# A change to a kernel

A Trainium2 kernel in raw Bass. Each change is traced through the code before it is run; then its result is given, and at the end why.

## The inputs

From the reference program:

~~~python
kernel_name = 'mk_gnn_preln_d4_gnn_r8_d6eeb2'
~~~

The reference program's inputs, by name, type and shape:

~~~text
x: float32 [1250, 512]
src: int32 [21250]
dst: int32 [21250]
edge_attr_128: float32 [21250, 128]
edge_weight: float32 [21250]
edge_weight1: float32 [21250, 1]
L0_gnn_W_self: float32 [512, 512]
L0_gnn_W_neigh: float32 [512, 512]
L0_gnn_bias: float32 [512]
L0_gnn_gamma: float32 [512]
L0_gnn_beta: float32 [512]
L1_gnn_W1: float32 [512, 256]
L1_gnn_b1: float32 [256]
L1_gnn_W2: float32 [256, 512]
L1_gnn_b2: float32 [512]
L2_gnn_W1: float32 [512, 640]
L2_gnn_b1: float32 [512]
L2_gnn_W2: float32 [512, 512]
L2_gnn_b2: float32 [512]
L2_gnn_W_ih: float32 [1536, 512]
L2_gnn_W_hh: float32 [1536, 512]
L2_gnn_b_ih: float32 [1536]
L2_gnn_b_hh: float32 [1536]
L2_gnn_gamma: float32 [512]
L2_gnn_beta: float32 [512]
L2_gnn_run_mean: float32 [512]
L2_gnn_run_var: float32 [512]
L3_gnn_W: float32 [512, 512]
L3_gnn_b: float32 [512]
~~~

## The kernel

This version passes the check below. Parts that the changes do not touch are left out, as marked.

~~~python
from contextlib import ExitStack
from itertools import islice
import concourse.bass as bass
from concourse import mybir
ACT = mybir.ActivationFunctionType
ALU = mybir.AluOpType
AX = mybir.AxisListType
F32 = mybir.dt.float32
F32R = mybir.dt.float32r
BF16 = mybir.dt.bfloat16
I32 = mybir.dt.int32
N = 1250
E = 21250
D = 512
HID = 256
NB = 10
ROW = 17
TR = 7
TE = TR * ROW
NW = 313
GW = [125, 125, 73]
GN = [125, 125, 63]
LB = 125
LT = 18
LCAP = LT * 128
SE = 125
# ... lines 27 to 32 stand in the diff
    def wait(self, *after):
        for t in after:
            if t is None:
                continue
            if isinstance(t, list):
                self.wait(*t)
                continue
            sem, value = t
            if self.seen.get(sem.name, 0) < value:
                self.seen[sem.name] = value
                self.ops.append(lambda e, sem=sem, value=value: e.wait_ge(sem, value))
    def do(self, fn, *after):
        self.wait(*after)
        self.n += 1
        self.ops.append(lambda e: fn(e).then_inc(self.sem, 1))
        return (self.sem, self.n)
    def quiet(self, fn, *after):
        self.wait(*after)
        self.ops.append(fn)
    def last(self):
        return (self.sem, self.n)
    def flag(self, cell, *after):
        self.wait(*after)
        def fn(e):
            self.reg = e.alloc_register("flag_" + self.sem.name)
            e.reg_load(self.reg, cell)
        self.ops.append(fn)
    def note(self):
        self.n += 1
        self.ops.append(lambda e: e.sem_inc(self.sem, 1))
        return (self.sem, self.n)
    def branch(self, fn):
# ... lines 65 to 67 left out
        self.ops.append(op)
# ... lines 69 to 71 left out
class Slot:
    def __init__(self, sem):
        self.sem, self.n = sem, 0
    def load(self, eng, out, in_, *after):
        eng.wait(*after)
        self.n += 16
        eng.ops.append(lambda e: e.dma_start(out, in_).then_inc(self.sem, 16))
        return (self.sem, self.n)
def rows(b):
    return 128 if b < NB - 1 else N - 128 * (NB - 1)
def got(e, sem, n):
    e.wait_ge(sem, n)
    e.sem_inc(sem, -n)
def chain_ops(e, sem, *fns):
    for fn in fns:
        fn(e).then_inc(sem, 1)
        got(e, sem, 1)
def weave(*gens):
    gens = list(gens)
    while gens:
        for g in list(gens):
            if next(g, gens) is gens:
                gens.remove(g)
# ... lines 95 to 100 stand in the diff
    BASE = 16512
    def sb(name, shape, dt, off):
        return nc.alloc_sbuf_tensor_at(name, shape, dt, offset=BASE + off)
    slots = {}
    def slot(name):
        if name not in slots:
            slots[name] = Slot(sem("d_" + name))
        return slots[name]
    pe, act, dve, pool, sp = (Engine(sem(n)) for n in ("s_pe", "s_act", "s_dve", "s_pool", "s_sp"))
    off = 0
    def const(name, shape, dt):
        nonlocal off
        size = 2 if dt == BF16 else 4
        for s in shape[1:]:
            size *= s
        t = sb(name, shape, dt, off)
        off += (size + 31) // 32 * 32
# ... lines 118 to 144 left out
    SUM = [const(f"sum{i}", [128, NB], F32) for i in range(2)]
# ... lines 146 to 164 left out
    P_X = 19552
    assert off <= P_X, off
    P_LO = P_X + 20480
    P_HI = P_LO + 51200
    P_Y = P_HI + 51200
# ... lines 170 to 200 left out
    HT = [[sb(f"ht{s}{p}", [128, 4, 128], F32R, P_H + 4096 + 4096 * s + 2048 * p) for p in range(2)] for s in range(2)]
# ... lines 202 to 215 left out
    AG = [[sb(f"ag{c}{p}", [128, 2, (512, 512, 256)[c]], F32R, P_Y + (0, 8192, 16384)[c] + (4096, 4096, 2048)[c] * p) for p in range(2)] for c in range(3)]
# ... lines 217 to 226 left out
    GRAW = sb("graw", [128, 2, 4, 384], F32, P_LO + 20480)
    EAR = [sb(f"ear{i}", [128, 6, 128], F32, P_LO + 40960 + 3072 * i) for i in range(3)]
    EA = [[sb(f"ea{i}{p}", [128, 2, 128], F32R, P_HI + 36864 + 1024 * (2 * i + p)) for p in range(2)] for i in range(4)]
    SH = [sb(f"sh{i}", [128, LB + 1, 6], F32R, (P_W, P_W + 3072, P_HI + 45056)[i]) for i in range(3)]
# ... lines 231 to 236 left out
    TT = [sb(f"tt{p}", [128, 4, 256], F32R, P_LO + 24576 + 4096 * p) for p in range(2)]
    DKS = sb("dks", [65, 1280], F32, P_HI + 20480)
    B2S = sb("b2s", [65, D], F32, P_HI + 25600)
    AGT = [sb("agt0", [128, 4, 1280], F32R, P_Y), sb("agt1", [128, 4, 1280], F32R, P_X)]
    DK = sb("dk", [65, 1280], F32R, P_GAM)
    B2K = sb("b2k", [65, D], F32R, P_WP + 1536)
    IO_S = sb("io_s", [128, LB + 1, 6], BF16, P_WP)
# ... lines 244 to 247 left out
    GW_ = [[sb("gw00", [128, 2, 4, 384], F32R, P_W), sb("gw01", [128, 2, 4, 384], F32R, P_W + 12288)],
# ... lines 249 to 263 left out
    imprecise = dict(allow_small_or_imprecise_dtypes=True)
    pool.do(lambda e: e.iota(TH[:, 0:NW], [[4, NW]], base=0, channel_multiplier=0, **imprecise))
    c_th = pool.do(lambda e: e.iota(TH[:, NW:], [[LB, 10]], base=0, channel_multiplier=0, **imprecise))
    for t in MV:
        pool.do(lambda e, t=t: e.memset(t[:, :, :], 1.0))
    c_nh = pool.do(lambda e: e.memset(NHALF[:, :], -0.5))
    for t in (ONE_B, ONE_F, DR):
        pool.do(lambda e, t=t: e.memset(t[:, :], 1.0))
# ... lines 272 to 279 left out
    c_io = pool.do(lambda e: e.iota(TBASE[:, :], [[LB, 10], [0, LT]], base=62, channel_multiplier=0, **imprecise))
# ... lines 281 to 298 left out
    t_st = [{} for _ in range(5)]
    t_ln = [{} for _ in range(5)]
# ... lines 301 to 309 left out
    def row_starts():
# ... lines 311 to 315 left out
        t_cmp.append(t)
# ... lines 317 to 331 left out
    t_h, t_tr, t_hth, t_htl, t_sg, t_sgm, t_s, t_gh, t_gl = ({} for _ in range(9))
    t_wh = [[None] * 4, [None] * 4]
    t_wl = [[None] * 4, [None] * 4]
    def wsplit(m, k):
        t_wh[m][k] = act.do(lambda e: e.activation(WSN[m][0][:, k, :], WRAW[m][:, k, :], ACT.Copy), l_w[m][k])
        t_wl[m][k] = dve.do(lambda e: e.tensor_tensor(WSN[m][1][:, k, :], WRAW[m][:, k, :], WSN[m][0][:, k, :].bitcast(F32), ALU.subtract), t_wh[m][k])
# ... lines 338 to 350 left out
    def ht_hi(l, b, ps, hi, *after):
        n = rows(b)
        src = ps.rearrange("p (k n) -> p k n", k=4)[:, :, :n]
        t_hth[l, b] = act.do(lambda e: e.activation(hi[:, :, :n], src, ACT.Copy), t_tr[l, b], *after)
    def ht_lo(l, b, ps, hi, lo, *after):
        n = rows(b)
        src = ps.rearrange("p (k n) -> p k n", k=4)[:, :, :n]
        t_htl[l, b] = dve.do(lambda e: e.tensor_tensor(lo[:, :, :n], src, hi[:, :, :n].bitcast(F32), ALU.subtract), t_hth[l, b], *after)
    def sg(b, m):
# ... lines 360 to 362 left out
        for x, (k, p, w) in enumerate(mm):
# ... lines 364 to 371 left out
    def g_hi(b):
        n = rows(b)
        t_gh[b] = act.do(lambda e: e.activation(G[0][:n, b, :], bank(4 + b % 2)[:n, :], ACT.Copy), t_sg[b])
# ... lines 375 to 378 left out
    def g_lo(b):
        n = rows(b)
        t_gl[b] = dve.do(lambda e: e.tensor_tensor(G[1][:n, b, :], bank(4 + b % 2)[:n, :], G[0][:n, b, :].bitcast(F32), ALU.subtract), t_gh[b])
# ... lines 382 to 395 left out
        fn = lambda e, i=i: e.matmul(bank(6)[:1, 8:18], ONE_B[:125, :], CMP[:125, i, NW:], start=(i == 0), stop=(i == NB - 1))
# ... lines 397 to 402 left out
    for g0, g1, n in ((0, 2, 125), (2, 3, GN[2])):
        t_idx = dve.do(lambda e, g0=g0, g1=g1, n=n: e.tensor_scalar(IDX[:n, g0:g1], bank(6)[:n, g0:g1], float(N - TR), 2.0 * ROW, ALU.min, ALU.mult), t_cnt)
# ... lines 405 to 408 left out
    for g in range(3):
        for t, src, lst, name in ((GI, io["ei"], l_gi, "gi"), (GF, io["ef"], l_gf, "gf")):
# ... lines 411 to 413 left out
            pool.ops.append(lambda e, g=g, t=t, src=src, s=s: e.indirect_dma_start(
# ... lines 415 to 419 left out
    for b in range(NB):
        h, r = divmod(b, 5)
        s_mi.n += 32
        def fn(e, b=b, h=h, r=r):
            v = e.value_load(OFFS[0:1, b:b + 1], min_val=0, max_val=E - LCAP)
            for a in range(2):
                e.dma_start(MI[LT * r:LT * (r + 1), h, a, :], io["sd"][a:a + 1, bass.ds(v, LCAP)].rearrange("a (j p) -> (a j) p", p=128)).then_inc(s_mi.sem, 16)
        sp.ops.append(fn)
# ... lines 428 to 432 left out
    def codes(g):
# ... lines 434 to 440 left out
        w = [act.do(lambda e, a=a: e.activation(tw[:n, a, :].rearrange("p (j c) -> p j c", c=ROW), GF[:n, g, :, ROW * a:ROW * (a + 1)], ACT.Copy),
                    l_gf[g], t_ct.get(g - 2), t_codes.get(g - 2)) for a in range(2)]
        a = dve.do(lambda e: e.tensor_scalar(v(dl), dst, WCOL[:n, g:g + 1], -1.5, ALU.subtract, ALU.add), l_gi[g], c_io)
# ... lines 444 to 467 left out
        t_cd.append(f)
        t_codes[g] = [f]
        t_pre[g] = [c, d, w]
    def codes_trans(g):
        n = GN[g]
        oc, rc, tw, ps = TMP[5], TMP[4], TWF[g % 2], bank(6 + g % 2)
        free = [t_cnt, t_offs, t_idx] if g == 0 else ([] if g == 1 else t_codes[0])
        for k, t in enumerate((oc[:n, g, :], rc[:n, g, :], tw[:n, 0, :], tw[:n, 1, :])):
            fn = lambda e, k=k, t=t: e.transpose(ps[:TE, 128 * k:128 * k + n], t, IDENT[:n, :n])
            if k < 3:
                pe.quiet(fn, t_pre[g], c_id, free)
            else:
                t_ct[g] = pe.do(fn)
    def codes_evac(g):
# ... lines 482 to 491 left out
        y = dve.do(lambda e: e.tensor_tensor(WR[:TE, :, :n], wps, WP[:TE, 0:2, cols], ALU.subtract), y)
# ... lines 493 to 495 left out
        y = dve.do(lambda e: e.tensor_tensor(WP[:TE, 4:6, cols], WR[:TE, :, :n], WP[:TE, 2:4, cols], ALU.subtract), y)
        yield
        t_codes[g].append(y)
# ... lines 499 to 511 left out
    def codes2_evac():
# ... lines 513 to 515 left out
        y = dve.do(lambda e: e.tensor_tensor(DLF[:, :], ps[:, 256:436], TBASE[:, :], ALU.subtract), t_c2["t"], c_io)
# ... lines 517 to 536 left out
    def degrees():
        for g in range(3):
            l = slot("degd").load(sp, degd[:, 0:4 * NW].rearrange("m (w l) -> w m l", l=4)[125 * g:125 * g + GN[g]], CDEG[:GN[g], g, :, :], t_cd)
        for m in range(2):
            slot("deg").load(sp, DR[NB * m:NB * m + 9, :], degd[m, 0:1152].rearrange("(b p) -> b p", p=128), l, c_ms)
            t_deg["l"] = slot("deg").load(sp, DR[NB * m + 9:NB * m + 10, 0:N - 1152], degd[m:m + 1, 1152:N])
# ... lines 543 to 546 left out
    def dinv1():
# ... lines 548 to 558 left out
        a = dve.do(lambda e: e.tensor_tensor(DTMP[:, :], DTMP[:, :], DMASK[:, :], ALU.subtract), a)
# ... lines 560 to 574 left out
    def onehots(i, k):
# ... lines 576 to 578 left out
        free = t_build.get(x - 4)
        need = t_codes[min(2, (w0 + nw - 1) // 125)]
        a = dve.do(lambda e: e.tensor_tensor(r[:TE, :, 0, :nw], IO_R[:TE, :, :nw], RC[:TE, sl].unsqueeze(1).to_broadcast([TE, 40, nw]), ALU.is_equal), free, need, c_io)
# ... lines 582 to 622 left out
        for m, (dst, after) in enumerate(((C[i % 2][:, :, :], [t_prw.get(i - 2)]),
                                          (AW[:, i, :, :], [t_sg[NB - 1], t_s[NB - 1], t_ms9] if i > 2 else [t_wl, t_wh]),
                                          (W1S[i % 2][:, :, :], [l_st.get(i - 2), t_cmp, t_cnt]))):
# ... lines 626 to 629 left out
    q_ld, q_oh, q_mm, q_ev, q_cs, q_sum, q_st, q_nx, q_v, q_dr, q_dt, q_ns, q_w, q_fx, q_gi, q_z, q_ts = (
        sem("q_" + n) for n in ("ld", "oh", "mm", "ev", "cs", "sum", "st", "nx", "v", "dr", "dt", "ns", "w", "fx", "gi", "z", "ts"))
# ... lines 632 to 800 left out
    def w1_split():
        l_w1 = slot("w1raw").load(sp, W1RAW[:, :, :], io["L1_W1"].rearrange("(k p) o -> p k o", p=128), t_codes[2], t_c2["c"])
        t_w1.append(act.do(lambda e: e.activation(W1P[0][:, :, :], W1RAW[:, :, :], ACT.Copy), l_w1))
        t_w1.append(pool.do(lambda e: e.tensor_tensor(W1P[1][:, :, :], W1RAW[:, :, :], W1P[0][:, :, :].bitcast(F32), ALU.subtract), t_w1[0]))
# ... lines 805 to 830 left out
    t_pr, t_x1, t_xb, t_self, t_y, t_yh, t_yl, t_sq = ({} for _ in range(8))
# ... lines 832 to 874 left out
    def square(l, j):
        n = rows(j)
        t_sq[l, j] = act.do(lambda e: e.activation(JUNK2[:n, :], X[:n, j, :], ACT.Square, bias=NM[l - 1][:n, j:j + 1], accum_out=SQS[l - 1][:n, j:j + 1]), t_nm[l, j], t_w1, t_sq.get("last"))
        t_sq["last"] = t_sq[l, j]
# ... lines 879 to 903 left out
    def y_prod(j):
        n = rows(j)
        ps = bank(1)[:n, 0:HID]
        hi, lo = HT[j % 2]
        mm = [(k, a, w) for k in range(4) for a, w in ((0, 0), (0, 1), (1, 0))]
        for x, (k, a, w) in enumerate(mm):
# ... lines 910 to 917 left out
    def y_hi(j):
        n = rows(j)
        t_yh[j] = act.do(lambda e: e.activation(Y[0][:n, j, :], bank(1)[:n, 0:HID], ACT.Copy, scale=DINV[:n, j:j + 1]), t_y[j], t_deg["d"])
    def y_lo(j):
        n = rows(j)
        t_yl[j] = dve.do(lambda e: e.scalar_tensor_tensor(Y[1][:n, j, :], bank(1)[:n, 0:HID], DINV[:n, j:j + 1], Y[0][:n, j, :].bitcast(F32), ALU.mult, ALU.subtract), t_yh[j])
        yield
    def lo_part(l, b, ps, hi, lo, *after):
        ht_lo(l, b, ps, hi, lo, *after)
# ... lines 927 to 936 left out
    for s, batches in enumerate(quarters):
# ... lines 938 to 951 left out
        if q == 0 and i >= 2:
            other.append(l0_sum(i - 2))
        if q == 1 and i >= 2:
            other.append(rstd(1, i - 2))
        if q == 1 and i >= 1:
            add_beta(i - 1)
        if q == 2 and i >= 2:
            other.append(l0_norm(i - 2))
        if q == 2 and i >= 3:
            other.append(lo2(i - 3))
        if q == 3 and i >= 2:
            other.append(rstd(2, i - 2))
# ... lines 964 to 966 left out
        if q == 0 and i >= 4:
            other.append(y_lo(i - 4))
# ... lines 969 to 975 left out
    t_p1, t_xf, t_xh, t_xl, t_p2, t_agh, t_agl, t_w2, t_t2, t_ss, t_x2, t_hadd, t_p, t_pb = ({} for _ in range(14))
    built = [t_build[max(t_build)], t_ev[max(t_ev)]]
    EARLY = 7
    def a_hi(d):
        t_ah[d] = act.do(lambda e: e.activation(AHI[:, d, :, :], AW[:, d, :, :], ACT.Copy), t_self[d], t_all[d], t_ms9, t_prw[NB - 2 if d == NB - 2 else NB - 1])
    def a_lo(d, eng):
        t_al[d] = eng.do(lambda e: e.tensor_tensor(ALO[:, d, :, :], AW[:, d, :, :], AHI[:, d, :, :].bitcast(F32), ALU.subtract), t_ah[d])
# ... lines 983 to 985 left out
    def prod1(d, q0, q1):
        n = rows(d)
        ps = bank(2 + d // 2)[:n, HID * (d % 2):HID * (d % 2 + 1)]
        for q, a, w in [(q, 0, w) for q in range(q0, q1) for w in range(2)] + [(q, 1, 0) for q in range(q0, q1)]:
            kk = rows(q)
            first, end = d % 2 == 0 and q == a == w == 0, d % 2 == 1 and q == NB - 1 and a == 1
            fn = lambda e, q=q, a=a, w=w, kk=kk, first=first, end=end: e.matmul(ps, (AHI, ALO)[a][:kk, d, q, :n], Y[w][:kk, q, :], start=first, stop=end)
# ... lines 993 to 997 left out
    def conv1(d):
# ... lines 999 to 1005 left out
        t_xh[d] = act.do(lambda e: e.activation(X1S[0][:n, d, :], XF[i][:n, :], ACT.Copy), t, l_st[8], l_st[9], built)
        t_xl[d] = dve.do(lambda e: e.tensor_tensor(X1S[1][:n, d, :], XF[i][:n, :], X1S[0][:n, d, :].bitcast(F32), ALU.subtract), t_xh[d])
# ... lines 1008 to 1082 left out
    t_pk = dve.do(lambda e: e.tensor_tensor(PK[:, 12:16], PV[:, 28:32], PK[:, 12:16], ALU.subtract), t)
    t_w2p = [act.do(lambda e: e.activation(W2P[0][:, :, :], W2RAW[:, :, :], ACT.Copy), l_w2, t_y[8], t_y[9])]
    t_w2p.append(pool.do(lambda e: e.tensor_tensor(W2P[1][:, :, :], W2RAW[:, :, :], W2P[0][:, :, :].bitcast(F32), ALU.subtract), t_w2p[0]))
# ... lines 1086 to 1092 left out
    def prod2(c, f, q):
# ... lines 1094 to 1096 left out
        for x, (a, w) in enumerate(((0, 0), (1, 0), (0, 1))):
# ... lines 1098 to 1107 left out
    def p2_parts(c):
        hi, lo = AG[c]
        if c < 2:
            return [(f, hi[:, f, :], lo[:, f, :], p2_bank(c, f)) for f in range(2)]
        return [(1, hi[:, :, :], lo[:, :, :], bank(1).rearrange("p (f n) -> p f n", f=2))]
    def p2_hi(c):
        for f, h, _, ps in p2_parts(c):
            t_agh[c, f] = act.do(lambda e, h=h, ps=ps: e.activation(h, ps, ACT.Copy), t_p2[c, f], t_p1[9])
    def p2_lo(c):
        for f, h, l, ps in p2_parts(c):
            t_agl[c, f] = dve.do(lambda e, h=h, l=l, ps=ps: e.tensor_tensor(l, ps, h.bitcast(F32), ALU.subtract), t_agh[c, f], t_p1[9])
            yield
    def w2prod(b):
# ... lines 1121 to 1125 left out
        for x, (f, a, w) in enumerate(mm):
# ... lines 1127 to 1132 left out
            else:
                t_w2[b] = pe.do(fn)
    def conv2(b):
        n = rows(b)
        t2 = T2[b]
        t_t2[b] = dve.do(lambda e: e.scalar_tensor_tensor(t2[:n, :], bank(4 + b % 2)[:n, :], DINV[:n, b:b + 1], B2R[:n, :], ALU.mult, ALU.add),
                         t_w2[b], l_b2, t_x1[9], t_xb[9], t_w2p, p2 if b > 3 else None)
# ... lines 1140 to 1162 left out
    pd = nc.dram_tensor("p_scratch", [N, D], F32).ap()
    xhd = nc.dram_tensor("xh_scratch", [N, D], F32).ap()
    l_pd, l_xh = {}, {}
    def relu3(b):
        n = rows(b)
        norm_relu(3, b, X[:n, b, :], RSTD3[:, b:b + 1], t_ln[3][b], t_x2[b], t_tr.get((3, b - 2)), t_hadd.get(b - 2), t_w2p, [t_x2[x] for x in range(4)], [t_ss[x] for x in range(4)])
        t_hadd[b] = pool.do(lambda e: e.tensor_tensor(X[:n, b, :], X[:n, b, :], H[b % 2][:n, :], ALU.add), t_h[3, b], t_x2[b])
        l_xh[b] = slot("xh").load(sp, xhd[128 * b:128 * b + n, :], X[:n, b, :], t_hadd[b])
    def trans3(b):
        ps = bank(b % 2)
        trans(3, b, ps, t_hth.get((3, b - 2)), t_htl.get((3, b - 2)), t_agl[2, 1] if b % 2 else t_agl[0, 1])
        ht_hi(3, b, ps, HTF[0][:, b], p2)
    def lo3(b):
        ht_lo(3, b, bank(b % 2), HTF[0][:, b], HTF[1][:, b], p2)
        yield
    def p_prod(b):
# ... lines 1179 to 1181 left out
        for x, (k, a, w) in enumerate(mm):
# ... lines 1183 to 1186 left out
        t_p[b] = pe.do(lambda e: e.matmul(ps, ONEK[:, :n], V1K[:, :], start=False, stop=True), t_v1)
        t_pb[b] = act.do(lambda e: e.activation(PB[b % 2][:n, :], ps, ACT.Copy), t_p[b], l_pd.get(b - 2), p2)
# ... lines 1189 to 1194 left out
    t_io = pool.do(lambda e: e.iota(IO_S[:, :, :], [[1, LB + 1], [0, 6]], base=-62, channel_multiplier=0, **imprecise), t_build[max(t_build)], t_oh[max(t_oh)])
# ... lines 1196 to 1203 left out
    p2 = []
# ... lines 1205 to 1218 left out
    p2.extend([t_p2[0, 1], t_p2[1, 1], t_p2[2, 1]])
# ... lines 1220 to 1223 left out
    def va_split(k):
        t_va[0].append(act.do(lambda e: e.activation(VA[0][:, k, :], VARAW[:, k, :], ACT.Copy), l_va, p2))
        t_va[1].append(pool.do(lambda e: e.tensor_tensor(VA[1][:, k, :], VARAW[:, k, :], VA[0][:, k, :].bitcast(F32), ALU.subtract), t_va[0][k]))
# ... lines 1227 to 1230 left out
    t_v1 = t_v1 + [act.do(lambda e: e.activation(V1K[:, :], V1S[:, :], ACT.Copy), l_v1, p2)]
    t_v1.append(dve.do(lambda e: e.tensor_tensor(V1K[32:33, :], V1S[32:33, :], V1K[32:33, :].bitcast(F32), ALU.subtract), t_v1[-1]))
    t_vb = [act.do(lambda e: e.activation(VB[0][:, :], VBRAW[:, :], ACT.Copy), l_vb, p2)]
    t_vb.append(pool.do(lambda e: e.tensor_tensor(VB[1][:, :], VBRAW[:, :], VB[0][:, :].bitcast(F32), ALU.subtract), t_vb[0]))
# ... lines 1235 to 1237 left out
    for p in range(2):
        t_pad = pool.do(lambda e, p=p: e.memset(HTF[p][:, NB - 1, :, N - 1152:].bitcast(F32), 0.0), p2)
    l_v2 = slot("v2raw").load(sp, V2RAW[:, :, :], io["L2_W2T"].rearrange("(k p) o -> p k o", p=128), t_va)
    for r in (0, 32, 64):
        l_k = [slot("dks").load(sp, DKS[r:r + 1, :N], degd[0:1, 0:N], p2),
               slot("b2s").load(sp, B2S[r:r + 1, :], io["L2_b2"].rearrange("(a n) -> a n", a=1), p2)]
    t_k, t_v2 = [], [[], []]
    def k_rows():
        t = pool.do(lambda e: e.memset(DK[:, :].bitcast(F32), 0.0), t_x2[0], t_x2[1], t_xf[9])
        yield
        for r in (0, 32, 64):
            a = dve.do(lambda e, r=r: e.tensor_copy(DK[r:r + 1, :N], DKS[r:r + 1, :N]), l_k, t)
# ... lines 1250 to 1252 left out
        t_k.append(dve.do(lambda e: e.tensor_tensor(DK[64:65, :N], DKS[64:65, :N], DK[64:65, :N].bitcast(F32), ALU.subtract), a))
        yield
        t_k.append(dve.do(lambda e: e.tensor_tensor(B2K[32:33, :], B2S[32:33, :], B2K[32:33, :].bitcast(F32), ALU.subtract), b))
        yield
    def v2_split(k):
        t_v2[0].append(act.do(lambda e: e.activation(V2[0][:, k, :], V2RAW[:, k, :], ACT.Copy), l_v2, t_k))
        t_v2[1].append(pool.do(lambda e: e.tensor_tensor(V2[1][:, k, :], V2RAW[:, k, :], V2[0][:, k, :].bitcast(F32), ALU.subtract), t_v2[0][k]))
    NU = NB * LT // 2
    UB = LT // 2
    t_ea, t_eal, t_z, t_zp, t_zh, t_zl, t_sc, t_s2, t_ts, t_tt, t_tth, t_ttl, t_ag, t_agth, t_agtl = ({} for _ in range(15))
    l_ea, l_zp = {}, {}
    def load_ea(c):
        b, i = divmod(6 * c, LT)
        s = slot(f"ear{c % 3}")
        sp.wait([t_eal.get(3 * (c - 3) + i) for i in range(3)], p2)
        s.n += 16
        def fn(e):
            v = e.value_load(OFFS[0:1, b:b + 1], min_val=0, max_val=E - LCAP)
            if i:
                v = v + 128 * i
# ... lines 1273 to 1289 stand in the diff
    def gather(u):
        i, before = zslot(u)
        s = slot(f"zp{i}")
        pool.wait(t_zl.get(before), l_pd[8], l_pd[9], t_c2["c"])
        op = dict(compute_op=ALU.add) if added(u) else {}
        if added(u):
            pool.wait(t_zp[u])
        for h in range(2):
            s.n += 16
            pool.ops.append(lambda e, h=h: e.indirect_dma_start(
                ZP[i][:, h, :], None, pd, bass.IndirectOffsetOnAxis(ap=SIDX[:, 2 * u + h:2 * u + h + 1], axis=0), **op).then_inc(s.sem, 16))
        l_zp[u] = (s.sem, s.n)
    def scatter_rows(g):
        t_s2[g] = dve.do(lambda e: e.tensor_tensor(SH[g % 3][:, :, :], IO_S[:, :, :], SDL[:, 6 * g:6 * g + 6].unsqueeze(1).to_broadcast([128, LB + 1, 6]), ALU.is_equal),
                         t_io, t_c2["c"], [t_sc.get(3 * (g - 3) + i) for i in range(3)], [t_x2[x] for x in (4, 5, 6)], p2)
        yield
    def zbank(u):
        return bank(2 * (u % 2), 2)
    def z_prod(u):
        for h in range(2):
            ps = bank(2 * (u % 2) + h)
            for x, (a, w) in enumerate(((0, 0), (0, 1), (1, 0))):
                fn = lambda e, a=a, w=w, x=x, h=h, ps=ps: e.matmul(ps, EA[u % 4][a][:, h, :], VB[w][:, :], start=(x == 0), stop=(x == 2))
                pe.wait((t_eal if a else t_ea)[u], t_vb, t_zp.get(u - 2), t_hth[3, 8], t_htl[3, 8], t_hth[3, 9], t_htl[3, 9], t_agl[1, 0], t_agl[1, 1])
                if (h, x) == (1, 2):
                    t_z[u] = pe.do(fn)
                else:
                    pe.quiet(fn)
    def z_add(u):
        z = ZP[zslot(u)[0]][:, :, :].rearrange("p h n -> p (h n)")
        if added(u):
            t_zp[u] = act.do(lambda e: e.activation(z, zbank(u), ACT.Copy), t_z[u], t_zl.get(zslot(u)[1]), t_tr[3, 8], t_tr[3, 9], t_hadd[8], t_hadd[9], t_vb, t_v1, t_ss[9])
        else:
            t_zp[u] = dve.do(lambda e: e.tensor_tensor(z, zbank(u), z, ALU.add), t_z[u], l_zp[u])
    def z_hi(k):
        u = order[k]
        t_zh[u] = act.do(lambda e: e.activation(ZSH[k % 3][:, :, :], ZP[zslot(u)[0]][:, :, :], ACT.Relu), t_zp[u], l_zp[u], t_sc.get(before(k, 3)), t_v2)
    def z_lo(k):
        u = order[k]
        t_zl[u] = dve.do(lambda e: e.scalar_tensor_tensor(ZSL[k % 2][:, :, :], ZP[zslot(u)[0]][:, :, :], 0.0, ZSH[k % 3][:, :, :].bitcast(F32), ALU.max, ALU.subtract),
                         t_zh[u], t_sc.get(before(k, 2)), t_p[9])
    def scatter(k):
        u = order[k]
        b = u // UB
        mates = [x for x in order if x // UB == b]
        ps = bank(4 + b % 2)[:LB, :]
        for h in range(2):
            t = 2 * u + h
            for p in range(2):
                z = (ZSH[k % 3], ZSL[k % 2])[p]
                first, end = u == mates[0] and h == p == 0, u == mates[-1] and h == p == 1
                fn = lambda e, h=h, t=t, z=z, first=first, end=end: e.matmul(ps, SH[t // 6 % 3][:, :LB, t % 6], z[:, h, :], start=first, stop=end)
                pe.wait(t_s2[t // 6], t_zh[u], t_zl[u] if p else None)
                if first:
                    pe.wait(t_tth.get(b - 2), t_ttl.get(b - 2), t_t2[8], t_t2[9])
                if h == p == 1:
                    t_sc[u] = pe.do(fn)
                else:
# ... lines 1348 to 1354 stand in the diff
        return bank(4 + b % 2).rearrange("p (k n) -> p k n", k=4)[:, :, :LB]
    def t_trans(b):
        ps = bank(4 + b % 2)
        for k in range(4):
            fn = lambda e, k=k: e.transpose(ps[:, 128 * k:128 * k + LB], TS[b % 2][:LB, 128 * k:128 * (k + 1)], IDENT[:LB, :LB])
            if k < 3:
                pe.quiet(fn, t_ts[b], l_tf[b])
            else:
                t_tt[b] = pe.do(fn)
    def tt_hi(b):
        hi = TT[0][:, :, LB * (b % 2):LB * (b % 2 + 1)]
        t_tth[b] = act.do(lambda e: e.activation(hi, tview(b), ACT.Copy), t_tt[b], t_ag.get(b // 2 - 1), t_tpad)
    def tt_lo(b):
        hi, lo = (TT[p][:, :, LB * (b % 2):LB * (b % 2 + 1)] for p in range(2))
        t_ttl[b] = dve.do(lambda e: e.tensor_tensor(lo, tview(b), hi.bitcast(F32), ALU.subtract), t_tth[b], t_ag.get(b // 2 - 1))
        yield
    def agg(j, m):
        ps = bank(6 + m // 2)[:, 256 * (m % 2):256 * (m % 2 + 1)]
        pe.quiet(lambda e: e.matmul(ps, B2K[:, 128 * m:128 * (m + 1)], DK[:, 2 * LB * j:2 * LB * j + 256], start=True, stop=False),
                 t_k, t_agth.get(j - 1), t_agtl.get(j - 1), t_pb[8], t_pb[9])
        mm = [(k, a, w) for k in range(4) for a, w in ((0, 0), (1, 0), (0, 1))]
        for x, (k, a, w) in enumerate(mm):
            fn = lambda e, k=k, a=a, w=w, x=x: e.matmul(ps, V2[w][:, k, 128 * m:128 * (m + 1)], TT[a][:, k, :], start=False, stop=(x == 11))
            pe.wait(*((t_ttl if a else t_tth)[2 * j + i] for i in range(2)), t_v2)
            if (m, x) == (3, 11):
                t_ag[j] = pe.do(fn)
            else:
                pe.quiet(fn)
    def agg_hi(j):
        src = bank(6, 2).rearrange("p (m n) -> p m n", m=4)[:, :, :2 * LB]
        dst = AGT[0][:, :, 2 * LB * j:2 * LB * (j + 1)]
        t_agth[j] = act.do(lambda e: e.activation(dst, src, ACT.Copy), t_ag[j], t_apad)
    def agg_lo(j):
        src = bank(6, 2).rearrange("p (m n) -> p m n", m=4)[:, :, :2 * LB]
        dst, hi = (AGT[p][:, :, 2 * LB * j:2 * LB * (j + 1)] for p in (1, 0))
        t_agtl[j] = dve.do(lambda e: e.tensor_tensor(dst, src, hi.bitcast(F32), ALU.subtract), t_agth[j], t_apad)
        yield
    t_gate, t_gwh, t_gwl, t_gr, t_gz, t_tn, t_gn, t_hh, t_gd, t_gt, t_x3 = ({} for _ in range(11))
    l_gw = {}
    def load_gw(m):
        if m:
            l_gw[m] = [slot("graw").load(sp, GRAW[:, :, :, :], io["L2_Wg"][m], t_gwl[m - 1], t_ag[NB // 2 - 1])]
        else:
            l_gw[0] = [slot(f"graw{i}").load(sp, GR0[i][:, :], io["L2_Wg"][0, :, i // 4, i % 4, :],
                                             [t_eal[NU - 9 + 3 * (i // 2) + x] for x in range(3)] if i < 6 else [t_p[9], t_vb, t_t2[9]]) for i in range(8)]
    def gw_split(m):
        hi, lo = GW_[m % 2]
        after = [t_gate[m - 2, 2, 3]] if m > 1 else [t_ag[NB // 2 - 1], t_z[NU - 1]] if m else [t_zl[NU - 1], t_zl[NU - 2], t_zl[NU - 3], t_sc[NU - 4], t_sc[NU - 5], t_sc[NU - 6]]
        t_gwh[m], t_gwl[m] = [], []
        for i in range(8):
            raw = GRAW[:, i // 4, i % 4, :] if m else GR0[i][:, :]
            h, l = hi[:, i // 4, i % 4, :], lo[:, i // 4, i % 4, :]
            t_gwh[m].append(act.do(lambda e, raw=raw, h=h: e.activation(h, raw, ACT.Copy), l_gw[m][i] if m == 0 else l_gw[m], after))
            eng = pool if m else dve
            t_gwl[m].append(eng.do(lambda e, raw=raw, h=h, l=l: e.tensor_tensor(l, raw, h.bitcast(F32), ALU.subtract), t_gwh[m][i], after))
    def gates(m, c):
        b0, nb = CH[c]
        n = 128 * nb
        i = (3 * m + c) % 2
        need = (2, 4, 4)[c]
        for x, (g, mats) in enumerate(((0, (1, 0)), (2, (1,)), (2, (0,)), (1, (1, 0)))):
            ps = bank(4 * i + x)[:, :n]
            mm = [(mat, k, a, w) for mat in mats for k in range(4) for a, w in ((0, 0), (1, 0), (0, 1))]
            for y, (mat, k, a, w) in enumerate(mm):
                rhs = HTF[a][:, b0:b0 + nb, k, :] if mat else AGT[a][:, k, 128 * b0:128 * b0 + n]
                fn = lambda e, ps=ps, mat=mat, k=k, w=w, g=g, rhs=rhs, y=y, e2=len(mm) - 1: e.matmul(
                    ps, GW_[m % 2][w][:, mat, k, 128 * g:128 * (g + 1)], rhs, start=(y == 0), stop=(y == e2))
                pe.wait((t_gwl if w else t_gwh)[m][4 * mat + k])
                if y == 0:
                    pe.wait(t_pad, free_gate(m, c, x))
                if not mat:
                    pe.wait([t_agth[j] for j in range(need + 1)], [t_agtl[j] for j in range(need + 1)], t_apad)
                if y < len(mm) - 1:
                    pe.quiet(fn)
                else:
                    t_gate[m, c, x] = pe.do(fn)
            yield
# ... lines 1432 to 1434 left out
    def free_gate(m, c, x):
        q = prev(m, c, 2)
        if q is not None:
            return [t_x3[q]] if x == 0 else [t_tn[q]] if x in (1, 2) else [t_gz[q]]
        if c == 0:
            return [t_zp[NU - 1], t_zp[NU - 2]]
        return [t_tth[NB - 1], t_ttl[NB - 1], t_tth[NB - 2], t_ttl[NB - 2], t_pv, t_agth[NB // 2 - 1], t_agtl[NB // 2 - 1]]
    def gru(m, c):
# ... lines 1443 to 1447 left out
        after = [t_gd[q], t_gt[q]] if q else [t_sc[NU - 1], t_z[NU - 1], t_v2, t_gwh[0], t_gwl[0]]
# ... lines 1449 to 1456 left out
        t = dve.do(lambda e: e.tensor_tensor(DD, HH, T, ALU.subtract), t_gn[m, c], t_hh[m, c], after)
# ... lines 1458 to 1486 left out
    UO = sb("uo", [SE, 5, LB], F32, P_H + 3072)
    UT = sb("ut", [LB, D], F32, P_H + 6144)
# ... lines 1489 to 1511 left out
    def general2_pe(e):
        def spread(start, stop):
            got(e, q_oh, 1)
            for j in range(5):
                t = e.matmul(bank(j)[:LB, :], UO[:, j, :], UP[:, :], start=start, stop=stop)
# ... lines 1517 to 1527 left out
    def general2_dve(e):
        for ticket in [t_hth[3, 8], t_htl[3, 8], t_hth[3, 9], t_htl[3, 9], t_agl[1, 0], t_agl[1, 1], t_t2[8], t_t2[9], l_pd[8], l_pd[9],
                       t_io, t_tr[3, 8], t_tr[3, 9], t_hadd[8], t_hadd[9], t_w2[9], *t_vb]:
            e.wait_ge(*ticket)
        chain_ops(e, q_v, lambda e: e.memset(SDL[:, :], 2000.0), lambda e: e.memset(UP[:, :], 0.0))
        for g in range(2):
            e.memset(UO[:, :, :], 0.0).then_inc(q_oh, 1)
            with e.Fori(0, SN):
                got(e, q_z, 1)
                chain_ops(
# ... lines 1538 to 1540 left out
                    lambda e: e.tensor_scalar(UF[:, 0:1], UI[:, 1:2], float(62 + 5 * LB * g), None, ALU.subtract),
                    *(lambda e, j=j: e.tensor_scalar(UO[:, j, :], IO_S[:SE, :LB, 0], float(LB * j), UF[:, 0:1], ALU.add, ALU.is_equal) for j in range(4)))
                e.tensor_scalar(UO[:, 4, :], IO_S[:SE, :LB, 0], float(4 * LB), UF[:, 0:1], ALU.add, ALU.is_equal).then_inc(q_oh, 1)
            got(e, q_ev, 1)
            e.memset(UO[:, :, :], 0.0).then_inc(q_oh, 1)
            for j in range(5):
                got(e, q_ev, 1)
                chain_ops(e, q_v, lambda e: e.tensor_copy(UT[:, :], bank(j)[:LB, :]))
                e.sem_inc(q_st, 1)
            got(e, q_nx, 1)
        e.sem_inc(q_w, 3)
    for c in range(3):
        load_ea(c)
    chain_3 = seq(l1_add(1), norms(2), l1_add(2))
    side = seq(k_rows())
    for b in range(NB):
        if b + 1 < NB:
            trans3(b + 1)
        if b + 2 < NB:
            relu3(b + 2)
        if b in (5, 6):
# ... lines 1562 to 1573 stand in the diff
    def fix_t(b):
        sp.wait(t_ts[b])
        def fix(e):
            e.dma_start(TS[b % 2][:LB, :], tsd[b]).then_inc(q_ts, 16)
# ... lines 1578 to 1649 stand in the diff
    l_a1, l_out = {}, {}
    t_w3 = [[], []]
    def w3_split():
        l_w3 = slot("w3raw").load(sp, W3RAW[:, :, :], io["L3_WT"].rearrange("(k p) o -> p k o", p=128), t_gwh[3], t_gwl[3])
        for k in range(4):
            t_w3[0].append(act.do(lambda e, k=k: e.activation(W3[0][:, k, :], W3RAW[:, k, :], ACT.Copy), l_w3, t_gate[2, 2, 3]))
            t_w3[1].append(pool.do(lambda e, k=k: e.tensor_tensor(W3[1][:, k, :], W3RAW[:, k, :], W3[0][:, k, :].bitcast(F32), ALU.subtract), t_w3[0][k], t_gate[2, 2, 3]))
    def load_a1(b):
        l_a1[b] = slot(f"a1r{b % 2}").load(sp, A1R[b % 2][:, :, :rows(b)], aw1d[b].rearrange("p (q d) -> p q d", q=NB)[:, :, :rows(b)],
                                           t_a1h.get(b - 2), t_a1l.get(b - 2), l_st[8], l_st[9], t_gate[3, 2, 3])
    def a1_split(b):
        n = rows(b)
        t_a1h[b] = act.do(lambda e: e.activation(A1[b % 2][0][:, :, :n], A1R[b % 2][:, :, :n], ACT.Copy), l_a1[b], t_o.get(b - 2), t_gate[3, 2, 3])
        t_a1l[b] = pool.do(lambda e: e.tensor_tensor(A1[b % 2][1][:, :, :n], A1R[b % 2][:, :, :n], A1[b % 2][0][:, :, :n].bitcast(F32), ALU.subtract), t_a1h[b], t_o.get(b - 2))
    def stat3(*blocks):
        for b in blocks:
            yield from lnstat(4, b, X3[:rows(b), b, :], t_x3[3, b // 4])
# ... lines 1667 to 1680 left out
    def h3_trans(b):
        ps = bank(1 + b % 2)
        trans(4, b, ps, t_hth.get((4, b - 2)), t_htl.get((4, b - 2)), t_tn[3, 1])
        hi, lo = HT3[b % 3]
        ht_hi(4, b, ps, hi, t_g3.get(b - 3), t_w3, t_gate[2, 2, 3])
        ht_lo(4, b, ps, hi, lo, t_g3.get(b - 3))
    def g3_prod(b):
# ... lines 1688 to 1690 left out
        for x, (k, a, w) in enumerate(mm):
# ... lines 1692 to 1700 left out
        t_g3h[b] = act.do(lambda e: e.activation(G3[0][:n, b, :], ps, ACT.Copy), t_g3[b], t_gate[3, c, 3], t_hh[3, c])
        t_g3l[b] = dve.do(lambda e: e.tensor_tensor(G3[1][:n, b, :], ps, G3[0][:n, b, :].bitcast(F32), ALU.subtract), t_g3h[b])
    def o_prod(b):
# ... lines 1704 to 1706 left out
        for x, (q, a, w) in enumerate(mm):
# ... lines 1708 to 1721 left out
    for s3 in range(12):
        m, c = divmod(s3, 3)
        if s3:
            for x, _ in enumerate(gates(m, c)):
# ... lines 1726 to 1730 left out
        if c == 1 and m < 3:
            gw_split(m + 1)
            if m < 2:
                load_gw(m + 2)
# ... lines 1735 to 1771 left out
    with nc.Block() as block:
        @block.tensor
        def _(e):
            pe.run(e)
        @block.vector
        def _(e):
            dve.run(e)
        @block.scalar
        def _(e):
            act.run(e)
        @block.gpsimd
        def _(e):
            pool.run(e)
        @block.sync
        def _(e):
            sp.run(e)
def kernel(**i):
# ... lines 1789 to 1808 left out
    io = {n: nc.dram_tensor(n, a.shape, mybir.dt.from_np(a.dtype), kind="ExternalInput").ap() for n, a in arrays.items()}
    out = nc.dram_tensor("out", (N, D), F32, kind="ExternalOutput").ap()
# ... lines 1811 to 1813 left out
~~~

## The check

Each version is built for the chip and then run in the instruction-level simulator with its race detector on. The run must end, and the outputs must be finite and agree with the reference within bounds. A version can fail by a data race, a semaphore race, a deadlock, NaN or inf, wrong values, a read of memory that it has not written, or a refusal by the build. The simulator fills memory that was never written with NaN and refuses most reads of bytes that still belong to an earlier tile.

## Change 1, to the kernel above

~~~diff
--- before.py
+++ after.py
@@ -27,6 +27,11 @@
 SN = E // SE
 FIRST = 4
 META = 14
+ZN = 3
+ADDED = [u for u in range(82) if u % 2 == 1]
+LO_POOL = [u for u in range(90) if u % 2 == 0]
+AT = {"ea_hi": (-2.9, -2.9), "ea_lo": (-2.8, -2.8), "z": (0, 0), "add": (.1, .1), "gather": (-4, 0), "hi": (.5, 4.6), "lo": (1.6, 5.7), "sc": (3.3, 7.4), "rows": 0}
+FIRST_GATES = (4, 6, 8, 11)
 class Engine:
     def __init__(self, sem):
         self.sem, self.n, self.ops, self.seen = sem, 0, [], {}
@@ -95,6 +100,40 @@
 def seq(*gens):
     for g in gens:
         yield from g
+def plan(n, added, zslot, order):
+    t = {}
+    for g in range(n // 3):
+        t["rows", g] = -4
+    for u in range(n):
+        for name, d in AT.items():
+            t[name, u] = u + d[added(u)] if name != "rows" else t["rows", u] if u < n // 3 else 0
+    for u in range(n // 3, n):
+        del t["rows", u]
+    later = lambda x, *on: max([t[x]] + [t[o] + .001 for o in on if o in t])
+    place = {u: k for k, u in enumerate(order)}
+    was = None
+    while was != t:
+        was = dict(t)
+        for u in range(n):
+            k = place[u]
+            last = zslot(u)[1]
+            p = lambda d: order[k - d] if k >= d else None
+            t["ea_hi", u] = later(("ea_hi", u), ("z", u - 4))
+            t["ea_lo", u] = later(("ea_lo", u), ("ea_hi", u))
+            t["z", u] = later(("z", u), ("ea_lo", u), ("add", u - 2), ("z", u - 1))
+            free = ("lo", last)
+            if added(u):
+                t["add", u] = later(("add", u), ("z", u), free)
+                t["gather", u] = later(("gather", u), ("add", u))
+            else:
+                t["gather", u] = later(("gather", u), free)
+                t["add", u] = later(("add", u), ("z", u), ("gather", u))
+            t["hi", u] = later(("hi", u), ("add", u), ("gather", u), ("sc", p(3)), ("hi", p(1)))
+            t["lo", u] = later(("lo", u), ("hi", u), ("sc", p(2)))
+            t["sc", u] = later(("sc", u), ("lo", u), ("rows", u // 3), ("sc", p(1)))
+        for g in range(3, n // 3):
+            t["rows", g] = later(("rows", g), *(("sc", 3 * (g - 3) + i) for i in range(3)))
+    return t
 def gnn(nc, io, out):
     ctx = ExitStack()
     sem = lambda name: ctx.enter_context(nc.semaphore(name))
@@ -1273,17 +1312,22 @@
             e.dma_start(EAR[c % 3][:, :, :].rearrange("p t n -> p (t n)"), io["eaT"][:, bass.ds(v, 768)]).then_inc(s.sem, 16)
         sp.ops.append(fn)
         l_ea[c] = (s.sem, s.n)
-    def ea_split(u):
-        raw = EAR[u // 3 % 3][:, 2 * (u % 3):2 * (u % 3) + 2, :]
+    def ea_raw(u):
+        return EAR[u // 3 % 3][:, 2 * (u % 3):2 * (u % 3) + 2, :]
+    def ea_hi(u):
+        t_ea[u] = act.do(lambda e: e.activation(EA[u % 4][0][:, :, :], ea_raw(u), ACT.Copy), l_ea[u // 3], t_z.get(u - 4), p2)
+    def ea_lo(u):
         hi, lo = EA[u % 4]
-        t_ea[u] = act.do(lambda e: e.activation(hi[:, :, :], raw, ACT.Copy), l_ea[u // 3], t_z.get(u - 4), p2)
-        t_eal[u] = (dve if added(u) else pool).do(lambda e: e.tensor_tensor(lo[:, :, :], raw, hi[:, :, :].bitcast(F32), ALU.subtract), t_ea[u])
+        t_eal[u] = (pool if u in LO_POOL else dve).do(lambda e: e.tensor_tensor(lo[:, :, :], ea_raw(u), hi[:, :, :].bitcast(F32), ALU.subtract), t_ea[u], t_z.get(u - 4))
+        c = u // 3 + 3
+        if u % 3 == 2 and c < NU // 3:
+            load_ea(c)
     def added(u):
-        return u % 2 == 1 and u < NU - 8
+        return u in ADDED
     slot_of, last_in = {}, {}
     def zslot(u):
         if u not in slot_of:
-            i = 3 * added(u) + sum(added(x) == added(u) for x in range(u)) % 3
+            i = (ZN if added(u) else 0) + sum(added(x) == added(u) for x in range(u)) % (6 - ZN if added(u) else ZN)
             slot_of[u] = (i, last_in.get(i))
             last_in[i] = u
         return slot_of[u]
@@ -1348,7 +1392,6 @@
                     pe.quiet(fn)
         if u == mates[-1]:
             t_scb[b] = t_sc[u]
-        return u == mates[-1]
     def t_out(b):
         t_ts[b] = act.do(lambda e: e.activation(TS[b % 2][:LB, :], bank(4 + b % 2)[:LB, :], ACT.Copy), t_scb[b], t_tt.get(b - 2), t_p[9])
     def tview(b):
@@ -1562,12 +1605,10 @@
             for k in (2 * b - 10, 2 * b - 9):
                 v2_split(k)
         if b > 6:
-            ea_split(b - 7)
+            ea_hi(b - 7)
+            ea_lo(b - 7)
         p_prod(b)
         weave(seq(*([lo3(b + 1)] if b + 1 < NB else [])), islice(chain_3, 8 if b < 2 else 4), islice(side, 3 if b > 1 else 0))
-        if b > 6:
-            weave(scatter_rows(b - 7))
-    load_ea(3)
     for eng, part in ((sp, general2_sp), (pool, general2_pool), (pe, general2_pe), (dve, general2_dve)):
         eng.branch(part)
     l_tf = {}
@@ -1578,72 +1619,52 @@
             e.wait_ge(q_ts, 16 * (b + 1))
         sp.branch(fix)
         l_tf[b] = sp.note()
-    AHEAD, LAG = 4, 3
-    turn = {u: u + AHEAD * added(u) for u in range(NU)}
-    order = sorted(range(NU), key=lambda u: (turn[u], u))
+    order = sorted(range(NU), key=lambda u: u + AT["hi"][added(u)])
+    due = plan(NU, added, zslot, order)
     t_scb = {}
+    events = []
+    def at(t, fn, *args):
+        events.append((t, len(events), fn, args))
     def before(k, n):
         return order[k - n] if k >= n else None
-    ahead = [u for u in range(NU) if not added(u)]
-    for u in range(3):
-        gather(ahead.pop(0))
-    for p, t in ((0, t_w2[9]), (1, l_xh[9])):
-        t_apad = pool.do(lambda e, p=p: e.memset(AGT[p][:, :, N:].bitcast(F32), 0.0), t, t_hadd[9])
-    for p in range(2):
-        t_tpad = pool.do(lambda e, p=p: e.memset(TT[p][:, :, 2 * LB:].bitcast(F32), 0.0), t_p[9])
-    k, rows_made, later = 0, 3, {}
-    def consume(k):
-        nonlocal rows_made
-        at = lambda x, *fns: later.setdefault(k + x, []).extend(fns)
-        for fn in later.pop(k, []):
-            fn()
-        v = k - LAG
-        if 0 <= v < NU and scatter(v):
-            b = order[v] // UB
-            at(1, lambda: t_out(b), lambda: fix_t(b))
-            at(3, lambda: t_trans(b))
-            at(4, lambda: tt_hi(b))
-            at(5, lambda: weave(tt_lo(b)))
-            if b % 2:
-                for m in range(4):
-                    at(6 + m, lambda m=m: agg(b // 2, m))
-                at(10, lambda: agg_hi(b // 2))
-                at(11, lambda: weave(agg_lo(b // 2)))
-        if k < NU:
-            z_hi(k)
-        if 0 <= k - 1 < NU:
-            z_lo(k - 1)
-        if rows_made < NU // 3 and all(3 * (rows_made - 3) + i in t_sc for i in range(3)):
-            weave(scatter_rows(rows_made))
-            rows_made += 1
-    for u in range(NU):
-        z_prod(u)
-        z_add(u)
-        if u + 3 < NU:
-            ea_split(u + 3)
-            if (u + 3) % 3 == 2 and (u + 3) // 3 + 3 < NU // 3:
-                load_ea((u + 3) // 3 + 3)
-        if added(u):
-            gather(u)
-        while k < NU and turn[order[k]] <= u:
-            consume(k)
-            k += 1
-        while ahead and ahead[0] <= u + 4 and zslot(ahead[0])[1] in t_zl:
-            gather(ahead.pop(0))
-    load_gw(0)
-    while k <= NU + 2:
-        consume(k)
-        k += 1
-        if k == NU + 1:
-            gw_split(0)
+    def run_gen(gen, *args):
+        weave(gen(*args))
+    place = {u: k for k, u in enumerate(order)}
+    fns = dict(ea_hi=ea_hi, ea_lo=ea_lo, z=z_prod, add=z_add, gather=gather, hi=lambda u: z_hi(place[u]), lo=lambda u: z_lo(place[u]), sc=lambda u: scatter(place[u]))
+    for (name, u), t in due.items():
+        if name == "rows":
+            at(t, run_gen, scatter_rows, u)
+        elif name[:2] != "ea" or u > 2:
+            at(t, fns[name], u)
+    for b in range(NB):
+        t = max(due["sc", u] for u in range(UB * b, UB * (b + 1)))
+        at(t + 1, t_out, b)
+        at(t + 1, fix_t, b)
+        at(t + 2.5, t_trans, b)
+        at(t + 3, tt_hi, b)
+        at(t + 4, run_gen, tt_lo, b)
+        if b % 2:
+            for m in range(4):
+                at(t + 5 + m, agg, b // 2, m)
+            at(t + 9, agg_hi, b // 2)
+            at(t + 10, run_gen, agg_lo, b // 2)
+    t = due["lo", NU - 1]
+    at(t - 3, load_gw, 0)
+    at(t + .5, gw_split, 0)
+    for x, d in enumerate(FIRST_GATES):
+        at(t + d, lambda: next(first))
+    first = gates(0, 0)
+    def pads():
+        for p, t in ((0, t_w2[9]), (1, l_xh[9])):
+            t_apad.append(pool.do(lambda e, p=p: e.memset(AGT[p][:, :, N:].bitcast(F32), 0.0), t, t_hadd[9]))
+        for p in range(2):
+            t_tpad.append(pool.do(lambda e, p=p: e.memset(TT[p][:, :, 2 * LB:].bitcast(F32), 0.0), t_p[9]))
+    t_apad, t_tpad = [], []
+    at(3.5, pads)
+    for _, _, fn, args in sorted(events, key=lambda x: x[:2]):
+        fn(*args)
     for b in range(NB):
         l_x3 = slot("x3").load(sp, X3[:rows(b), b, :], xhd[128 * b:128 * b + rows(b), :], t_z[NU - 1], t_zl[NU - 1], t_sc[NU - 1], (slot("xh").sem, slot("xh").n))
-    first = gates(0, 0)
-    while later:
-        if k in (NU + 5, NU + 7, NU + 9, NU + 12):
-            next(first)
-        consume(k)
-        k += 1
     weave(first)
     load_gw(1)
     t_g3, t_g3h, t_g3l, t_a1h, t_a1l, t_o, t_xo, t_xb3 = ({} for _ in range(8))
~~~

### Trace

1. Hunks, in order.
 - Constants `ZN=3`, `ADDED` (odd u below 82), `LO_POOL` (even u), `AT` offsets, `FIRST_GATES`.
 - `plan()`: pure Python; relaxes due times until stable.
 - `ea_split` becomes `ea_hi` (ACT) and `ea_lo` (Pool or DVE), touching EAR and EA; `ea_lo` now calls `load_ea`. `zslot` uses `ZN`.
 - `scatter` returns nothing.
 - In the b loop, `scatter_rows(0..2)` and the trailing `load_ea(3)` go.
 - The `consume` loop becomes a sorted event list; pads become lists; `load_gw(0)`, `gw_split(0)` and gates(0,0) become events; the X3 loads move after the events.

2. What can break. Many waits use `.get(...)`, and `wait` skips None. An event emitted before its producer silently loses a wait (race) or raises KeyError for `t_zp[u]` style reads. In return, every ticket waited on is one already emitted, so the new order cannot form a cycle. Each `.get` therefore needs its emission time checked.

3. Does `plan` run and stop? The conditional parses as `u + d[...]` for names other than rows, and rows keep -4. Rows 30..89 are set to 0 and then deleted. `p(d)` may be None, and `("sc", None)` is not in t, so it is ignored. Steady state needs almost no shifting, as below, so `was == t` is reached quickly.
 `zslot` records `last_in` on first call, so call order matters. The `plan` loop visits u = 0..89 ascending, before any gather. Index 3 + count%3 for added and count%3 for others equals the old mapping.

4. Order. Keys are u+.5 or u+4.6: 0, 2, 4, 1, 6, 3, 8, 5... as before. Near the end: 80, 77, 82, 83, 79, 84, 85, 81, 86, 87, 88, 89. Pairs 83/79 and 85/81 have swapped against the old tie rule. `mates` is computed from `order`, so start and stop flags follow.

5. Middle trip, even u: gather u-4, previous slot user u-6 has lo at u-4.4, so `t_zl.get(before)` exists. hi at u+.5 needs `t_sc` of p(3)=u-7, at u+.4. lo at u+1.6 needs sc of p(2)=u-2, at u+1.3. Odd u: add u+.1 needs lo(u-6) at u-.3; hi u+4.6 needs sc(u+1) at u+4.3; lo u+5.7 needs sc(u-2) at u+5.4. An added gather starts at offset 0 but `later` puts it at u+.101, after `t_zp[u]`. All exist when read.

6. Tail. hi(79) is pushed past sc(77)=84.4; lo(79) past sc(82)=85.3; hi(84) to 85.301; lo(84) to 86.301; hi(81) to 86.401; lo(81) to 87.301; hi(86) to 87.301; lo(86) to 88.301; sc(86)=89.3; gather(89) to 88.302, still before add(89)=89.1. lo(89)=90.6 and sc(89)=92.3. Every constraint that the code waits on is in `plan`: slot, ZSH depth 3, ZSL depth 2, rows.

7. EA and EAR. ea_hi(u) at u-2.9 needs `t_z[u-4]` at u-4: present. ea_lo follows and waits on both. At u=2, `load_ea(3)` is called after `t_eal[2]` is assigned, and its waits name t_eal 0..2. At u=86, c=31 fails `c < NU // 3`; the last load is c=29, from u=80. Could SP block earlier at `load_ea(3)`, now ahead of the P stores of p_prod(9)? It waits on Pool's t_eal[2], then ACT's t_ea[2], then l_ea[0] and p2, none of which needs a later SP entry. No cycle. Odd u from 83 now use DVE in place of Pool; both operands are SBUF and legal.

8. Rows. SH[g%3] is rewritten after sc of 3(g-3)..+2. For g=29: sc(79)=86.4, rows 86.401, first use sc(87)=90.3. Rows 0..2 now come after the DVE fallback branch, at -4, before sc(0)=3.3. They keep their waits on `t_io`, `t_c2`, `t_x2` and p2. If the fallback is taken, SDL is 2000 by then, so these rows are all zero, consistent with the later ones.

9. PSUM banks 4 and 5. Block b even: last sc 9b+14.4, t_out +1, transpose +2.5, tt_lo at 9b+18.4; block b+2 first scatter 9b+21.3. Block b odd: 9b+15.4, tt_lo 9b+19.4, next 9b+22.3. So `t_tth.get(b-2)` and `t_ttl.get(b-2)` exist. Block 7 finishes at 82.4; block 9 opens with sc(82)=85.3. `t_scb[b]` is set by the last mate, one unit before t_out. `fix_t` precedes the transpose, so `l_tf[b]` exists.

10. TT and agg. For odd b, agg m=3 is at 9b+23.4, and tt_hi(b+1) at 9b+26.4, so `t_ag.get(b//2-1)` exists. agg_hi and agg_lo at +9 and +10 precede the next pair's agg. Banks 6 and 7 are drained by `t_agth`, `t_agtl`.

11. Pads at 3.5: four memsets on Pool, kept as lists that `wait` unrolls, so each is waited on. First use is tt_hi(0) at 17.4. `t_apad` exists before the first event runs.

12. `load_gw(0)` at 87.6 reads t_eal[81..89]; t_eal[89] is emitted at 86.2. SP has by then emitted fix_t(8) at 87.4. `gw_split(0)` at 91.1 overwrites P_W, home of SH[0] and SH[1]. It waits for t_sc 84, 85, 86; does that cover 81, given the swap? sc(81) is issued before sc(86), and the Trainium skill's TensorE page has matmuls complete in program order. SH[1]'s last readers are 84..86, SH[0]'s are 81..83. Rows 87..89 use SH[2], elsewhere. ZP readers: t_zl 87..89, with earlier lo operations ahead in the same DVE counter. GR0, ZSH and ZSL addresses are left out, but the waits naming them are unchanged.

13. gates(0,0) steps at 94.6, 96.6, 98.6, 101.6. They use banks 0..3, waiting on `t_zp[89]` and `t_zp[88]`, and need agth 0..2, long emitted. Four `next` calls match four yields; `weave(first)` then finishes it. The X3 loads issue later on SP with the same waits; `gates` does not read X3.

14. Weighing. No dropped `.get` was found in first, middle or tail trips. The riskiest access is `gw_split(0)` overwriting SH after the tail reorder, closed by the waits on `t_sc[NU - 4]` through `t_sc[NU - 6]`. Remaining doubt lies in overlays on left-out lines. The forecast is a pass.

Verdict before the run: it passes the check (chance of passing: 84 in 100).

### Result

The version passed the check.

## Why change 1 passed

A near version failed with a data race:

~~~text
RaceCondition: Single-core race (core 0)
WRITE(zsh1_230) without proper synchronization with prior op READ(zsh1_230) which is PE instruction #3376, but this WRITE is only synchronized with PE instructions through #3356.
Prior Instruction I-4576 :  PE Matmult wait:S[s_act]>=516 out=[dt.float32@PS_set+2048:[[4096, 125], [1, 512]]] in=[dt.float32r@zsh1_230_set:[[1024, 128], [1, 512]], dt.float32r@sh1_221_set+4:[[756, 128], [6, 125]]] start_tensor_calc=False stop_tensor_calc=False tile_size=(128, 128) tile_position=(0, 0) 
[cut]
~~~

From that version to this one (the hunks that bear on the fault; 2 others are left out):

~~~diff
--- before.py
+++ after.py
@@ -101,4 +101,38 @@
     for g in gens:
         yield from g
+def plan(n, added, zslot, order):
+    t = {}
+    for g in range(n // 3):
+        t["rows", g] = -4
+    for u in range(n):
+        for name, d in AT.items():
+            t[name, u] = u + d[added(u)] if name != "rows" else t["rows", u] if u < n // 3 else 0
+    for u in range(n // 3, n):
+        del t["rows", u]
+    later = lambda x, *on: max([t[x]] + [t[o] + .001 for o in on if o in t])
+    place = {u: k for k, u in enumerate(order)}
+    was = None
+    while was != t:
+        was = dict(t)
+        for u in range(n):
+            k = place[u]
+            last = zslot(u)[1]
+            p = lambda d: order[k - d] if k >= d else None
+            t["ea_hi", u] = later(("ea_hi", u), ("z", u - 4))
+            t["ea_lo", u] = later(("ea_lo", u), ("ea_hi", u))
+            t["z", u] = later(("z", u), ("ea_lo", u), ("add", u - 2), ("z", u - 1))
+            free = ("lo", last)
+            if added(u):
+                t["add", u] = later(("add", u), ("z", u), free)
+                t["gather", u] = later(("gather", u), ("add", u))
+            else:
+                t["gather", u] = later(("gather", u), free)
+                t["add", u] = later(("add", u), ("z", u), ("gather", u))
+            t["hi", u] = later(("hi", u), ("add", u), ("gather", u), ("sc", p(3)), ("hi", p(1)))
+            t["lo", u] = later(("lo", u), ("hi", u), ("sc", p(2)))
+            t["sc", u] = later(("sc", u), ("lo", u), ("rows", u // 3), ("sc", p(1)))
+        for g in range(3, n // 3):
+            t["rows", g] = later(("rows", g), *(("sc", 3 * (g - 3) + i) for i in range(3)))
+    return t
 def gnn(nc, io, out):
     ctx = ExitStack()
@@ -1586,6 +1620,6 @@
         sp.branch(fix)
         l_tf[b] = sp.note()
-    due = lambda name, u: u + AT[name][added(u)]
-    order = sorted(range(NU), key=lambda u: due("hi", u))
+    order = sorted(range(NU), key=lambda u: u + AT["hi"][added(u)])
+    due = plan(NU, added, zslot, order)
     t_scb = {}
     events = []
@@ -1596,28 +1630,13 @@
     def run_gen(gen, *args):
         weave(gen(*args))
-    for u in range(NU):
-        if u > 2:
-            at(due("ea_hi", u), ea_hi, u)
-            at(due("ea_lo", u), ea_lo, u)
-        at(due("z", u), z_prod, u)
-        _, last = zslot(u)
-        free = due("lo", last) if last is not None else -99
-        if added(u):
-            at(max(due("add", u), free), z_add, u)
-            at(max(due("add", u), free), gather, u)
-        else:
-            at(max(due("gather", u), free), gather, u)
-            at(due("add", u), z_add, u)
-        k = order.index(u)
-        at(due("hi", u), z_hi, k)
-        at(due("lo", u), z_lo, k)
-        at(due("sc", u), scatter, k)
-    for g in range(NU // 3):
-        if g < 3:
-            run_gen(scatter_rows, g)
-        else:
-            at(max(due("sc", 3 * (g - 3) + i) for i in range(3)) + AT["rows"], run_gen, scatter_rows, g)
+    place = {u: k for k, u in enumerate(order)}
+    fns = dict(ea_hi=ea_hi, ea_lo=ea_lo, z=z_prod, add=z_add, gather=gather, hi=lambda u: z_hi(place[u]), lo=lambda u: z_lo(place[u]), sc=lambda u: scatter(place[u]))
+    for (name, u), t in due.items():
+        if name == "rows":
+            at(t, run_gen, scatter_rows, u)
+        elif name[:2] != "ea" or u > 2:
+            at(t, fns[name], u)
     for b in range(NB):
-        t = max(due("sc", u) for u in range(UB * b, UB * (b + 1)))
+        t = max(due["sc", u] for u in range(UB * b, UB * (b + 1)))
         at(t + 1, t_out, b)
         at(t + 1, fix_t, b)
~~~

The easiest place to break is `z_hi`. It guards ZSH[k % 3] with `t_sc.get(before(k, 3))`, and `wait` skips None, so the wait disappears if that scatter has not been emitted yet.

In steady state the margin is small. For even u, hi is at u+.5 and the needed scatter, of unit u-7, is at u+.4. After `ADDED` stops at 81, the order runs 80, 77, 82, 83, 79, 84. Unit 79 has k = 82, so it writes ZSH[1], last read by the scatter of 77 (k = 79).

The near version emitted hi(79) at 83.6 and sc(77) at 84.4, so the wait was lost. The message fits: a PE read of `zsh1_230` with `sh1_221_set+4` at `PS_set+2048`. Unit 77 gives t = 154, so SH[1] column 4, and block 8 gives bank 4. The writer is not printed; z_hi of unit 79 is the likely one. PE was covered only through #3356, short of #3376.

Here `t["hi", u] = later(("hi", u), ("add", u), ("gather", u), ("sc", p(3)), ("hi", p(1)))` moves hi(79) to 84.401, so the ticket exists. The `lo`, slot and rows terms do the same for ZSL, ZP and SH. The rule, that a wait needs an emitted ticket, comes from the code.

On a chip. No chip run of this version is shown, and a pass in the simulator leaves that open.

The trace in hindsight. The forecast was right. Step 6 decided it, by pushing hi(79) past sc(77) = 84.4; steps 2 and 5 gave the rule and the steady margins. One false phrase, in step 6: "Every constraint that the code waits on is in `plan`". `scatter` also waits on `t_tth.get(b - 2)` and `t_ttl.get(b - 2)`, which `plan` lacks; step 9 checks them separately. Step 14 named `gw_split(0)` as the riskiest access, while the near run failed in the ZSH reuse. The other recounted times, slots and banks agree. Step 7's P stores, and step 12 on GR0, ZSH and ZSL addresses, rest on left-out lines; the pass settles the overlay doubt for this simulator run only. The fallback argument of step 8 is not settled: no output shows whether that branch ran.

To carry over. When instructions are emitted by computed due times and waits look tickets up with `.get`, compare each reader's time with its producer's where the pattern changes, here the tail after `ADDED` ends, since a missing ticket drops the wait silently.
